# A change to a kernel

A Trainium2 kernel in raw Bass. Each change is traced through the code before it is run; then its result is given, and at the end why.

## The inputs

From the reference program:

~~~python
kernel_name = 'mk_adaln_attn_ffn_d1_seqx_r4_8f3e18'
~~~

The reference program's inputs, by name, type and shape:

~~~text
x: float32 [2, 1024, 256]
itok_Sx32_0_1023: int32 [1024, 32]
condB_uprev: float32 [2]
condB_tauraws: float32 [2]
cond_256: float32 [2, 64]
condB_bn2: float32 [2]
cond_1024: float32 [2, 256]
mask_SxS_bk0: bool [1024, 1024]
mask_Sx32_bk1: bool [1024, 32]
L0_cond_Wq: float32 [256, 256]
L0_cond_bq: float32 [256]
L0_cond_Wk: float32 [256, 256]
L0_cond_bk: float32 [256]
L0_cond_Wv: float32 [256, 256]
L0_cond_bv: float32 [256]
L0_cond_Wo: float32 [256, 256]
L0_cond_bo: float32 [256]
L0_attn_W_kqv: float32 [768, 256]
L0_attn_b_kqv: float32 [768]
L0_attn_W_proj: float32 [256, 256]
L0_attn_b_proj: float32 [256]
L0_cond2_tau_ctx: float32 []
L0_cond2_Wg: float32 [256, 512]
L0_cond2_bg: float32 [256]
L0_cond2_Wn1: float32 [64, 256]
L0_cond2_bn1: float32 [64]
L0_cond2_Wsoma: float32 [256, 256]
L0_cond2_bsoma: float32 [256]
L0_cond2_Wtemp: float32 [256, 256]
L0_cond2_btemp: float32 [256]
L0_cond2_Wout: float32 [256, 256]
L0_cond2_gamma: float32 [256]
L0_cond2_beta: float32 [256]
L0_ffn_router_w: float32 [8, 256]
L0_ffn_rg: float32 [8, 256, 1024]
L0_ffn_ru: float32 [8, 256, 1024]
L0_ffn_rd: float32 [8, 1024, 256]
L0_ffn_sg: float32 [256, 2048]
L0_ffn_su: float32 [256, 2048]
L0_ffn_sd: float32 [2048, 256]
~~~

## The kernel

This version passes the check below. Parts that the changes do not touch are left out, as marked.

~~~python
from contextlib import ExitStack
import concourse.bass as bass
from concourse import mybir
ALU = mybir.AluOpType
ACT = mybir.ActivationFunctionType
AX = mybir.AxisListType
F32 = mybir.dt.float32
BF16 = mybir.dt.bfloat16
F16 = mybir.dt.float16
U8 = mybir.dt.uint8
I32 = mybir.dt.int32
U32 = mybir.dt.uint32
P = 128
B, S, D, H = 2, 1024, 256, 16
DH = D // H
T = B * S
DC = D // P
NT = S // P
HALF = 512
NH = S // HALF
QUAD = 4
NQ = H // QUAD
HB = P // QUAD
K_SPARSE = 32
LAMBDA_MAX, ALPHA, SPARSE_THRESHOLD = 10.0, 5.0, 1.0
SCALE = 1.0 / DH ** 0.5
SPANS = P // K_SPARSE
SPAN = S // SPANS
GROUP = 32
GROUPS = SPAN // GROUP
N_PROB = 6
PARTS = 3
Q_PART = [0, 1, 2, 0, 1, 0]
K_PART = [0, 1, 0, 1, 0, 2]
ROWS = DH * len(Q_PART)
ROWS_M = ROWS + PARTS
NEG = -1e30
HUGE = 1e30
HN = D // 4
ND = 2
E, TOPK = 8, 2
I_R, I_S = 4 * D, 8 * D
CAP = max(int(1.25 * T / E), 1)
SLOTS = E * CAP
ZEROED = 5
TILES = 3
ROOM = TILES * P
PAIRS_OF = QUAD // 2
LEAD = 0.6
FIN_STEPS = 6
FIN_AT = (0, 1, 1, 3, 3, 5, 6, 7)
STACK_LOADS, LATER = 7, 4
EARLY_PRODUCTS = (4, 0)
DEN_FIRST = (8, 12)
PAUSE = ("pause",)
GAP = [PAUSE] * 8
POOL_UNITS = (0, 1, 3, 4, 5, 7)
PV_LAG = 4
SPLIT_FIRST, SPLIT_AT = (1, 1, 1), (1, 4, 5)
SETS_FIRST, SETS = 4, 2
TURNS = [*range(0, NT, 2), *range(1, NT, 2)]
HOTS, ROW_BUFS = 3, 4
BANKED = ("product", "v", "max", "turn", "y", "resid", "listed")
BANKS = 3
MIXED = ("n1", "mod", "gate", "soma", "temp", "tok", "hT")
STEPS_PER_COLUMN = 2
WEIGHT_KINDS = ("wabs", "wsum", "wsplit")
MIX_KINDS = (*MIXED, "mixprep", "ctx", "gated", "mul", "scan", "blend", "temporal", "inner", "stat", "ln", "hnorm", "square", "rms", "inv", "resid")
STAT_LAG = 3
BLOCKS, EARLY = 4, 2
BLOCK_AT = (1, 3, 0, 2)
RAW_AT = (0, 2)
EXPONENT = 0x7F800000
TOP = 2.0 ** 14
PAIRED = ((0, 0), (0, 1), (1, 0))
EARLY_AT = {0: (0.12, 0.2, 0.3, 0.4), 1: (0.42, 0.62, 0.72, 0.82)}
COLUMNS_S, COLUMNS_R = I_S // P, I_R // P
CHUNKS = T // HALF
TPC = HALF // P
FAR = 1e5
LN_EPS = 1e-5
RMS_EPS = 1.1920928955078125e-07
CF = dict(ident=(0, P), sel_num=(P, 2 * P), sel_den=(3 * P, 2 * P), iota_e=(5 * P, E), slot_e=(5 * P + E, E))
CF_W = 5 * P + 2 * E
CB = dict(ident=(0, P), neg_qk=(P, P), neg_kq=(2 * P, P), before=(3 * P, P), ones=(4 * P, P), iota=(5 * P, P))
CB_W = 6 * P
CB_AT = dict(ident=0, neg_qk=HALF, before=HALF + P, ones=HALF + 2 * P, iota=HALF + 3 * P)
JOBS = [(att, b, q) for att, b in ((0, 0), (0, 1), (1, 0), (1, 1)) for q in range(NQ)]
class Signal:
    def __init__(self, handle, keys, step=1):
        self.handle, self.step = handle, step
        self.value = {k: (i + 1) * step for i, k in enumerate(keys)}
        self.total = len(self.value) * step
    def after(self, key):
        return self.handle, self.value[key]
    @property
    def end(self):
        return self.handle, self.total
class Psum:
    def __init__(self, tiles, full, empty, keys):
        self.tiles, self.full, self.empty = tiles, full, empty
        n = len(tiles)
        self.turn = {k: (i % n, i // n) for i, k in enumerate(keys)}
    def tile(self, key):
        return self.tiles[self.turn[key][0]]
    def filled(self, key):
        i, n = self.turn[key]
        return self.full[i], n + 1
    def emptied(self, key):
        i, n = self.turn[key]
        return self.empty[i], n + 1
    def vacant(self, key):
        i, n = self.turn[key]
        return self.empty[i], n
    def full_sem(self, key):
        return self.full[self.turn[key][0]]
    def empty_sem(self, key):
        return self.empty[self.turn[key][0]]
class Waits:
    def __init__(self, engine):
        self.engine, self.known = engine, {}
    def wait_ge(self, mark):
        handle, value = mark
        if value > self.known.get(id(handle), 0):
            self.known[id(handle)] = value
            self.engine.wait_ge(handle, value)
def to_pool(n, u):
    return JOBS[n][0] == 0 and u % 8 in POOL_UNITS
def place(n, u):
    if JOBS[n][0]:
        half, v = (0, u) if u < NT else (1, u - NT)
    else:
        half, v = divmod(u, PAIRS_OF * NT)
    return half, *divmod(v, PAIRS_OF)
def units_of(n):
    return 3 * NT if JOBS[n][0] else PAIRS_OF * NH * NT
def unit_at(n, half, kt, pair):
    return (half * NT if JOBS[n][0] else half * PAIRS_OF * NT) + kt * PAIRS_OF + pair
def first_of(n, half, kt):
    return max(kt * P - half * HALF, 0) if JOBS[n][0] else 0
def last_kt(n, half):
    return TPC * (half + 1) - 1 if JOBS[n][0] else NT - 1
def on_diagonal(n, half, kt):
    return JOBS[n][0] == 1 and kt >= half * TPC
def projection(att, b):
    return [("product", att, b, qk, mc, h) for qk in range(2) for mc in range(DC) for h in range(NH)]
def with_splits(plan, at):
    out, due = [], []
    for u in plan:
        out.append(u)
        if u[0] in BANKED:
            due = [(wait - 1, part) for wait, part in due]
            out += [part for wait, part in due if wait == 0]
            due = [(wait, part) for wait, part in due if wait]
        if u[0] == "product":
            due += [(wait, (part, *u[1:])) for wait, part in zip(at, ("second", "middle", "third"))]
    return out + [part for _, part in sorted(due, key=lambda z: z[0])]
def maxima(n):
    causal = JOBS[n][0] == 1
    return [("max", n, h, qt, half) for h in range(QUAD) for qt in range(NT) for half in range(NH)
            if not causal or half * HALF < (qt + 1) * P]
def max_width(u):
    _, n, _, qt, half = u
    return min((half + 1) * HALF, (qt + 1) * P if JOBS[n][0] else S) - half * HALF
def finish(n):
    return [("fin", n, k) for k in range(FIN_STEPS)]
def mix_stages(b):
    def products(name, *key):
        return [(name, b, *key, h) for h in range(NH)]
    gates = [("ctx", b, 0), products("n1"), ("ctx", b, 1), PAUSE]
    gates.append([u for d in range(ND) for u in products("mod", d)] + products("gate", 0))
# ... lines 172 to 177 left out
    traces += [("inner", b, mc) for mc in range(DC)]
    tokens, tiles = [], range(b * NT, (b + 1) * NT)
    for t in range(b * NT, (b + 1) * NT + STAT_LAG):
        tokens += [("tok", b, t)] if t in tiles else []
        tokens += [("stat", b, t - STAT_LAG)] if t - STAT_LAG in tiles else []
    tokens += [("ln", b), PAUSE, PAUSE] + [("hnorm", b, g) for g in range(NT // TPC)] + [PAUSE] * 3
    tokens += [("hT", b, g, c) for g in range(NT // TPC) for c in range(DC)]
    return gates, traces, tokens + [("square", b), PAUSE, PAUSE, PAUSE, ("rms", b)]
def flat(units):
    return [v for u in units for v in (u if isinstance(u, list) else [u]) if v != PAUSE]
def mix_plan(b):
    plan = []
    for u in [u for stage in mix_stages(b) for u in stage if u != PAUSE]:
        if u[0] in ("scan", "temporal", "stat") and plan[-1][0] in ("mul", "blend", "tok"):
            plan[-1] = [plan[-1], u]
        else:
            plan.append(u)
    return plan
STAGES = {0: lambda: [("mixprep",)] + mix_stages(0)[0], 1: lambda: mix_stages(0)[1], 2: lambda: mix_stages(0)[2]}
def halves(chains, n=4):
    return [[z for u in part for z in (u, PAUSE, PAUSE)] for part in (chains[:n], chains[n:])]
def spread(items, lo, hi, cost):
    total = sum(cost(u) for u in items)
    at, out = 0.0, []
    for u in items:
        out.append((lo + (hi - lo) * at / total, u))
        at += cost(u)
    return out
def cut(items, share, cost):
    total, at, k = sum(cost(u) for u in items), 0.0, 0
    while k < len(items) and at + cost(items[k]) / 2 < share * total:
        at += cost(items[k])
        k += 1
    return items[:k], items[k:]
def max_cost(u):
    return 120 + max_width(u) if u[0] == "max" else 0 if u[0].endswith("load") else 900
def with_tables(steps):
    out = []
    for t in range(NT):
        out.append(("kb", 1, t))
        if t + 2 < NT:
            out.append(("kb_load", 1, t + 2))
        out += [u for u in steps if u[3] == t]
    return out
def max_stream(n):
    def of_job(m):
        if m >= len(JOBS):
            return []
        return with_tables(maxima(m)) if JOBS[m] == (0, 1, 0) else maxima(m)
    mine, after = of_job(n + 1), of_job(n + 2)
    if n:
        mine = cut(mine, 1 - LEAD, max_cost)[1]
    after = cut(after, 1 - LEAD, max_cost)[0]
    out = spread(mine, 0, LEAD, max_cost) if mine else []
    if n + 1 < len(JOBS):
        steps = finish(n + 1) + [None] + [("turn", n + 1)]
        out += [(LEAD + FIN_AT[k] / units_of(n), u) for k, u in enumerate(steps) if u]
    return out + (spread(after, LEAD, 1, max_cost) if after else [])
def first_plan():
    products = sorted(projection(0, 0), key=lambda u: u[4])
    n = len(products) // 2
    plan = products[:n]
    for g in range(GROUPS):
        plan += [("count", g)] + products[n + g:n + g + 1]
    plan = with_splits(plan, SPLIT_FIRST)
    stored = plan.index(("third", *products[n - 1][1:]))
    plan = plan[:stored + 1] + [("stack", 0)] + plan[stored + 1:] + [("lam",)]
    rows = [(0, t, half) for half in range(NH) for t in range(NT)]
    tables = [[("kw", *k), ("kw_sum", *k)] + [("kw_load", *z) for z in rows[i + 2:i + 3]] for i, k in enumerate(rows)]
    for t in range(NT):
        tables[NT - 2 + t].append(("count_store", t))
    for h in range(NH):
        tables[-2 - h].append(("x1", h))
    plan += [("kw_load", *k) for k in rows[:2]]
    steps = maxima(0)
    for k, t in enumerate(TURNS):
        plan += [("turn_count", t), ("kb", 0, t)] + [u for u in steps if u[2:4] == (0, t)]
        if k >= 2:
            plan += tables.pop(0)
    for k, u in enumerate([u for u in steps if u[2]]):
        plan.append(u)
        if k % 4 == 0 and tables:
# ... lines 260 to 263 left out
def outputs(att, b):
    return [("y" if att == 0 else "resid", b, mc, half) for mc in range(DC) for half in range(NH)]
def behind_job(n):
    att, b, q = JOBS[n]
    loads, units = [], []
    if n == 1:
        loads += [("late_loads",), ("kb_load", 1, 0), ("kb_load", 1, 1)]
# ... lines 271 to 277 left out
    if q % 2 and n + 1 < len(JOBS):
        gap, later = (stage[:len(stage) // 2], stage[len(stage) // 2:]) if stage else (GAP, GAP)
        loads.insert(0, ("num", att, b, q // 2))
        units += [PAUSE] * (LATER if (att, q) == (1, 1) else 0) + gap + [("inv", att, b, q // 2)] + later + [("times", att, b, q // 2)]
    else:
        units += stage
    if q == NQ - 1 and n + 1 < len(JOBS):
        units += GAP + outputs(att, b)
    return loads, units
def weight_units(name, k):
    zs = range(1 if name == "r" else 2)
    return [("wabs", name, k, z) for z in zs], [("wsum", name, k)], [("wsplit", name, k, z) for z in zs]
def early_weights(opened):
    out = [(opened + 0.03 * j, 2, j, units) for j, units in enumerate(weight_units("r", 0))]
    for k, at in EARLY_AT.items():
        for j, units in enumerate([[("ffnload", k)], *weight_units("s", k)]):
            out.append((opened + (1 - opened) * at[j], 3 + k, j, units))
    return out
def attention_plan():
    plan = []
    extras, more = halves(projection(0, 1))
    late, behind, begun = [], [], -1
    queue = [(n, u) for n in range(len(JOBS)) for u in range(units_of(n))]
    for i in range(len(queue) + PV_LAG):
# ... lines 302 to 305 left out
        if n != begun:
# ... lines 307 to 311 left out
            ends = [sum(cost[:k + 1]) / sum(cost) for k in range(last)]
            opened = ends[PV_LAG] if n else 0
            loads = [("stack", n + 2)] if n + 2 < len(JOBS) else []
            if n:
                front, units = behind_job(n - 1)
                loads += front
                extras += units
                if JOBS[n - 1][0] == 0 and JOBS[n - 1][2] == NQ - 1:
                    one, more = halves(projection(1, JOBS[n - 1][1]), EARLY_PRODUCTS[JOBS[n - 1][1]])
                    extras += one
            steps = [(opened + (0.9 - opened) * k / len(extras), 0, k, f) for k, f in enumerate(extras)]
            steps += [(at, 1, k, f) for k, (at, f) in enumerate(max_stream(n))]
            if n == len(JOBS) - 1:
                steps += early_weights(opened)
            steps = [(at, f) for at, _, _, f in sorted(steps)]
            extras, more = more, []
        if u == (PV_LAG + 1 if n else 0):
# ... lines 329 to 332 left out
        now = []
        while steps and (u >= last - 1 or steps[0][0] < ends[u]):
            now.append(steps.pop(0)[1])
        plan += flat(now[:1])
        if i < len(queue):
            plan.append(("score", n, u))
        if 0 < i <= len(queue):
            m, v = queue[i - 1]
            if JOBS[m][0] == 0 and not to_pool(m, v):
                plan.append(("weigh", m, v))
        plan += flat(now[1:])
        if i >= PV_LAG:
            m, v = queue[i - PV_LAG]
# ... lines 346 to 355 left out
    plan.append(("o", len(JOBS) - 1, 1))
    return first_plan() + with_splits(flat(plan), SPLIT_AT)
def route_plan(b):
    return [("logit", b), ("soft", b), ("pick", b)] + [PAUSE] * (4 * b) + [("pos", b), ("slots", b), ("send", b)]
def shared_plan(tc, others, at=None):
    plan = []
    for i in range(COLUMNS_S):
        plan.append(("gu", "s", tc, i))
        plan += at.get(i, []) if at else []
        if i:
            plan.append(("down", "s", tc, i - 1))
        for _ in range(STEPS_PER_COLUMN):
            if others:
                plan += flat([others.pop(0)])
    return plan + [("resT", tc), ("down", "s", tc, COLUMNS_S - 1)]
def expert_units(x):
    absolute, total, split = weight_units("e", x)
    return {0: absolute[:1], 1: absolute[1:], 2: total, 3: split[:1], 4: split[1:], 5: [("eload", x + 1)] * (x + 1 < E)}
def tail_plan():
    last, route = (1, 1, NQ // 2 - 1), route_plan(0)
    others = [("num", *last), *route[:3], ("inv", *last), *route[3:5], ("times", *last), *route[5:], PAUSE]
    others += [outputs(1, 1)[k:k + NH] for k in (0, NH)] + mix_plan(1)
    blocks = {}
    for k, i in ((EARLY, 1), (EARLY + 1, 6)):
        for j, units in enumerate(weight_units("s", k)):
            blocks[i + j] = units
        blocks[i + 2] = blocks[i + 2] + [("ffnload", k + 1)] * (k + 1 < BLOCKS)
    plan = [("ffnload", EARLY)] + shared_plan(0, others, blocks) + shared_plan(1, others) + flat(others)
    plan += [("eload", 0), ("down_load", 0), ("down_load", 1)]
    plan += shared_plan(2, route_plan(1), {i + COLUMNS_S - COLUMNS_R: z for i, z in expert_units(0).items()}) + [("fetch", 0)]
    for x in range(E):
        ahead = expert_units(x + 1) if x + 1 < E else {}
        for i in range(COLUMNS_R):
            plan.append(("gu", "e", x, i))
            plan += ahead.get(i, [])
            if i:
                plan.append(("down", "e", x, i - 1))
            if i == 3 and x + 1 < E:
                plan.append(("fetch", x + 1))
        plan.append(("down", "e", x, COLUMNS_R - 1))
        if x + 2 < E:
            plan.append(("down_load", x + 2))
        plan.append(("eout", x))
    tiles = [(t, k) for t in range(B * NT) for k in range(TOPK)]
    last = B * NT - TPC
    plan += [("gather", t) for t in range(AHEAD)]
    others = [PAUSE] * 4
    for t in range(B * NT):
        others += [[("combine", t), ("gather", t + AHEAD)] if t + AHEAD < B * NT else ("combine", t)]
    plan += shared_plan(CHUNKS - 1, others) + flat(others)
    return plan + [("total", t) for t in range(last, B * NT, 2)]
AHEAD = 4
def build(nc, A, out):
    with ExitStack() as ctx:
        def sem(name):
            return ctx.enter_context(nc.semaphore(name))
        def signal(name, keys, step=1):
            return Signal(sem(name), keys, step)
        def sb(name, shape, dt=F32, scope=None):
            return (scope or ctx).enter_context(nc.sbuf_tensor("sb_" + name, shape, dt))
        def dram(name, shape, dt):
            return nc.dram_tensor(name, shape, dt, kind="Internal").ap()
        def chunks(ap):
            return ap.rearrange("(c p) m -> p c m", p=P)
# ... lines 420 to 426 left out
        ATT = attention_plan()
        TAIL = tail_plan()
        PLAN = ATT + TAIL
        def of(*kinds):
            return [u for u in PLAN if u[0] in kinds]
        wide = [ctx.enter_context(nc.psum_tensor(f"wide{i}", [P, 2 * HALF], F32)) for i in range(3)]
        bank = [ctx.enter_context(nc.psum_tensor(f"bank{i}", [P, HALF], F32)) for i in range(2)]
        pv_bank, third = wide[2][:, 0:HALF], wide[2][:, HALF:2 * HALF]
        def tail_uses():
            keys = []
            for u in TAIL:
                if u[0] in (*MIXED, "resid", "logit", "pos", "wsum"):
                    keys.append(u)
                elif u[0] == "fetch":
                    keys += [("xT", u[1], c) for c in range(DC)]
            return keys
        def score_uses():
            return of("count", "turn_count", "score", "gu")
        banked = [u for u in ATT if u[0] in BANKED + MIXED + ("wsum",)]
        BK = Psum(bank + [third], [sem(f"bank_full{i}") for i in range(BANKS)],
                  [sem(f"bank_empty{i}") for i in range(BANKS)], banked)
        BT = Psum(bank, [sem(f"tail_full{i}") for i in range(2)], [sem(f"tail_empty{i}") for i in range(2)], tail_uses())
        SC = Psum(wide[:2], [sem(f"wide_full{i}") for i in range(2)], [sem(f"wide_empty{i}") for i in range(2)],
                  score_uses())
        PV = Psum([pv_bank], [None], [sem("pv_empty")], [u[1:] for u in of("o")])
        ACC = Psum(wide[2:], [None], [sem("acc_empty")], [("acc", *u[1:3]) for u in of("down") if u[3] == 0])
        def ring(u):
            return BK if u in BK.turn else BT
        cf = sb("const_f32", [P, P + 2 * E])
        cb = sb("const_bf16", [P, 2 * HALF], BF16)
        F = dict(ident=cf[:, 0:P], iota_e=cf[:, P:P + E], slot_e=cf[:, P + E:P + 2 * E])
        C = {k: cb[:, a:a + P] for k, a in CB_AT.items()}
# ... lines 459 to 466 left out
        def carve(*shape, rows=P):
            n = 1
            for k in shape:
                n *= k
            piece = pool_of_words[0:rows, carved[0]:carved[0] + n]
            carved[0] += n
            return piece.rearrange("p (a b) -> p a b", b=shape[1]) if len(shape) > 1 else piece
# ... lines 474 to 489 left out
        WEIGHTS = {u[1:]: i for i, u in enumerate(of("wsum"))}
# ... lines 491 to 494 left out
        got = [w[:, c] for w in (w_soma, w_temp, w_g) for c in range(w.shape[1])]
        assert AHEAD == len(got) // TOPK
        bias = sb("bias", [P, NT, S], BF16)
        h_tok = bias[:].rearrange("p a t -> p (a t)").bitcast(F32).rearrange("p (t n) -> p t n", n=D)
# ... lines 499 to 507 left out
        def s1(name, shape, dt=F32):
            return sb(name, shape, dt, ph1)
# ... lines 510 to 558 left out
        SPLIT = {
# ... lines 560 to 571 left out
        def s2(name, shape, dt=F32):
            return sb(name, shape, dt, ph2)
        COLS, ROWS_B = I_S // BLOCKS, COLUMNS_S // BLOCKS
        w_ffn = s2("ffn", [P, BLOCKS, 3, DC * COLS])
        ws16 = [[w_ffn[:, k, z].bitcast(F16).rearrange("p (s c m) -> p s c m", s=2, c=DC) for z in range(2)] for k in BLOCK_AT]
        wsd = [w_ffn[:, k, 2].rearrange("p (i n) -> p i n", n=D) for k in BLOCK_AT]
        sil = s2("sil", [P, 2, HALF])
        act_s = s2("act_s", [P, 3, HALF])
        best_f = s2("best_f", [P, B * NT, TOPK])
        lmax = s2("lmax", [P, B * NT])
        pick = s2("pick", [P, TOPK, B * NT, E])
        mask = s2("mask", [P, B * NT, E], BF16)
        before = s2("before", [P, B * NT + 1, E], BF16)
        far = s2("far", [P, B * NT, E])
        slot = s2("slot", [P, TOPK, B * NT])
        slot_w = s2("slot_w", [P, TOPK, B * NT], U32)
        slot_r = s2("slot_r", [P, TOPK, B * NT], U32)
        gain = s2("gain", [P, TOPK, B * NT])
# ... lines 590 to 595 left out
        def big_at(k, n):
            return big[:, k * S:(k + n) * S]
        act_e = big_at(12, 3)[:, 0:I_R // P * ROOM].rearrange("p (i n) -> p i n", n=ROOM)
        def columns_of(ap):
            return [ap[:, c] for c in range(ap.shape[1])]
# ... lines 601 to 603 left out
        MIX = [dict(ctx=in_y1, gate=in_gate, gated=in_gate, tr=[in_y1, in_gate], soma=in_hT, mod=in_hT, h1=in_gate[0][0:HN],
# ... lines 605 to 607 left out
        def w_slot(k):
            o = 3 * 2 * S * k
            g, u, dn = (big[:, o + j * 2 * S:o + (j + 1) * 2 * S] for j in range(3))
            return (*(z.bitcast(F16).rearrange("p (s c m) -> p s c m", s=2, c=DC) for z in (g, u)),
                    dn.rearrange("p (i n) -> p i n", i=I_R // P))
        expert_w = [w_slot(0), w_slot(1)]
        def raw_of(name, k, z):
            if name == "r":
                return w_rt
            if name == "e":
                return xT[:, :, 0:S] if z else pool_of_words[:, 0:DC * I_R].rearrange("p (c m) -> p c m", c=DC)
            piece = w_ffn[:, RAW_AT[z], 2] if k < EARLY else fetched[:, z * DC * COLS:(z + 1) * DC * COLS]
            return piece.rearrange("p (c m) -> p c m", c=DC)
        def parts_of(name, k, z):
            return w_rt16 if name == "r" else expert_w[k % 2][z] if name == "e" else ws16[k][z]
        def scale_of(name, k, z):
            return w_scale[:, WEIGHTS[name, k], z:z + 1]
        def gain_of(of_, x, i, z):
            key = WEIGHTS[("s", i // ROWS_B) if of_ == "s" else ("e", x)]
            return w_gain[:, key, z:z + 1]
# ... lines 628 to 641 left out
        PRODUCTS = {ab: [u for u in of("product") if u[1:3] == ab] for ab in ((0, 0), (0, 1), (1, 0), (1, 1))}
        SET = {u[1:]: i % len(SPLIT[ab]) for ab, us in PRODUCTS.items() for i, u in enumerate(us)}
# ... lines 644 to 653 left out
        PAIRS = [u[1:] for u in of("num")]
# ... lines 655 to 712 left out
        OUT_TILES = [u[1] for u in of("combine") if u[1] < B * NT - TPC] + [u[1] + k for u in of("total") for k in range(2)]
        done = signal("store_out", OUT_TILES, 16)
        V = {ab: [u for u in of("v") if u[1:3] == ab] for ab in ((0, 0), (0, 1), (1, 0), (1, 1))}
        LAST_PV = {n: [u for u in of("pv") if u[1] == n][-1] for n in range(len(JOBS))}
# ... lines 717 to 721 left out
        def heads_of(ap):
            return ap.rearrange("p (g t) -> p g t", g=PAIRS_OF)
        def prob_tile(key):
            return heads_of(prob[:, prob_at[key] % N_PROB, :])
        def weight_of(n, u):
            half, kt, _ = place(n, u)
            return weight[:, kt, half * HALF:(half + 1) * HALF].unsqueeze(1).broadcast_to([P, PAIRS_OF, HALF])
        def weight_ready(n, u):
            half, kt, _ = place(n, u)
            return weight_made(JOBS[n][1], kt, half)
        def weight_made(b, kt, half):
            return BK.emptied(("listed", b, kt, half)) if b else weight_p.after((b, kt, half, "sum"))
        def prob_vacant(key):
            i = prob_at[key] - N_PROB
            if i < 0:
                return ([z.end for z in count_qk_done] + [count_kq_done.end, weight_p.end, SC.filled(("turn_count", TURNS[-1]))] +
                        parts_stored(0, 0))
            return [pvdone.after(prob_use[i])]
        OUTS = {(att, b): [u for u in of("resid" if att else "y") if u[1] == b] for att in range(2) for b in range(B)}
        KWS = [u[1:] for u in of("kw")]
        MAXES = {n: [u for u in of("max") if u[1] == n] for n in range(len(JOBS))}
        TOKS = of("tok")
        NORMED = {(b, g): (("hnorm", b, g), "shift") for b in range(B) for g in range(NT // TPC)}
        IN_JUNK = {u: i for i, u in enumerate([u for u in of("max") if JOBS[u[1]][0] == 0 or u[3] // TPC == u[4]])}
        JUNKED = list(IN_JUNK)
        COUNTED = ("count", GROUPS - 1)
        def parts_stored(att, b, mcs=range(DC)):
            last = {SET[u[1:]]: u for u in PRODUCTS[att, b] if u[4] in mcs}
            return [parts_done[k].after((*u[1:], PARTS - 1)) for k, u in last.items()]
        def unit_ready(n, u):
            if on_diagonal(n, *place(n, u)[0:2]):
                return capped_p.after((n, u))
            return weigh_p.after((n, u)) if to_pool(n, u) else SC.emptied(("score", n, u))
        def down_done(kind, x, i):
            final = (COLUMNS_S if kind == "s" else COLUMNS_R) - 1
            return acc_done.after((kind, x)) if i == final else down_done_p.after(("down", kind, x, i))
        attention_done = [BK.emptied(u) for u in banked[-BANKS:]] + [PV.emptied((len(JOBS) - 1, NH - 1))]
        mixer_done = [ring(TOKS[-1]).filled(TOKS[-1]), mix_d.end, ln_d.after((("square", B - 1), NT - 1))]
        GUS = of("gu")
        GU = {u: i for i, u in enumerate(GUS)}
        GUS_S = [u for u in GUS if u[1] == "s"]
        SHARED = {u: i for i, u in enumerate(GUS_S)}
# ... lines 764 to 766 left out
        def _(e):
            w = Waits(e)
            def fetch_in(name, dst, src):
                e.dma_start(dst, src).then_inc(load[name].handle, 16)
# ... lines 771 to 780 left out
            def load_block(k):
                if k:
                    for z in range(2):
                        w.wait_ge(low_d.after(("wsplit", "s", k - 1, z)))
                for z, name in enumerate(("sg", "su")):
                    e.dma_start(raw_of("s", k, z), chunks(A[name])[:, :, k * COLS:(k + 1) * COLS]
                                ).then_inc(raw_in["s", z].handle, 16)
                e.dma_start(wsd[k], chunks(A["sd"])[:, k * ROWS_B:(k + 1) * ROWS_B]).then_inc(ffn_in[k].handle, 16)
# ... lines 789 to 840 left out
                    def all_parts(qk, n_parts):
                        return parts[att, b, qk, 0:n_parts].rearrange("p d h t -> (p d) h t")[:, heads]
                    def one_part(qk, part):
                        return parts[att, b, qk, part][:, heads].rearrange("d h t -> d (h t)")
# ... lines 845 to 934 left out
            for u in TAIL:
# ... lines 936 to 948 left out
                elif kind == "down_load":
# ... lines 950 to 953 left out
                    else:
                        w.wait_ge(down_done("e", x - 2, COLUMNS_R - 1))
                    e.dma_start(expert_w[x % 2][2], chunks(A["rd"][x])).then_inc(expert_in[x % 2].handle, 16)
                elif kind in ("num", "inv"):
                    division(u)
                elif kind == "fetch":
# ... lines 960 to 964 left out
                    for z in range(2):
                        w.wait_ge(low_d.after(("wsplit", "s", BLOCKS - 1, z)))
                    rows = slots_in[x * CAP:(x + 1) * CAP, :]
                    e.dma_start(xg[:, x % 2, 0:2], rows[0:2 * P, :].rearrange("(t p) n -> p t n", p=P)
# ... lines 969 to 977 left out
                elif kind == "combine" and u[1] in OUT_TILES[0:-TPC]:
                    t = u[1]
                    w.wait_ge(comb_d.after((t, TOPK - 1)))
                    e.dma_start(out[t * P:(t + 1) * P, :], y[:, t]).then_inc(done.handle, 16)
                elif kind == "total":
# ... lines 983 to 987 left out
        def _(e):
# ... lines 989 to 1000 left out
            def times(u):
                w.wait_ge(num_in[u[3]].after((*u[1:], 2 * QUAD - 1)))
                w.wait_ge(inv_in.after((*u[1:], 2 * QUAD - 1)))
                e.tensor_tensor(o_norm[:, u[3]], o_norm[:, u[3]], inv_b, ALU.mult).then_inc(times_p.handle, 1)
# ... lines 1005 to 1044 left out
            for u in TAIL:
                if u == ("eload", 0):
                    for z in range(2):
                        w.wait_ge(low_d.after(("wsplit", "s", BLOCKS - 1, z)))
                    e.memset(xg[CAP - 2 * P:P, :, TILES - 1], 0.0).then_inc(padded.handle, 1)
                    w.wait_ge(padded.after("rows"))
# ... lines 1051 to 1080 left out
        def _(e):
# ... lines 1082 to 1095 left out
            def act_out(u, dst, fn, bias_):
                h = u[-1]
                w.wait_ge(ring(u).filled(u))
                e.activation(dst[:, h * HALF:(h + 1) * HALF], ring(u).tile(u)[0:dst.shape[0]], fn,
                             bias=bias_).then_inc(ring(u).empty_sem(u), 1)
            def mix(u):
# ... lines 1102 to 1133 left out
                elif kind == "tok":
                    w.wait_ge(ring(u).filled(u))
                    e.activation(h_tok[:, u[2]], ring(u).tile(u)[:, 0:D], ACT.Copy).then_inc(ring(u).empty_sem(u), 1)
# ... lines 1137 to 1140 left out
                elif kind == "hT":
# ... lines 1142 to 1144 left out
                    e.activation(hT[b][:, 0, c, g * HALF:(g + 1) * HALF], ring(u).tile(u)[:], ACT.Copy,
# ... lines 1146 to 1150 left out
            def weight_high(u):
                _, name, k, z = u
                w.wait_ge(scale_d.after((("wsum", name, k), "scale")))
                if name == "e" and k >= 2:
                    w.wait_ge(SC.filled(("gu", "e", k - 2, COLUMNS_R - 1)))
                elif name == "e":
                    for mark in mixer_done:
                        w.wait_ge(mark)
                e.activation(parts_of(name, k, z)[:, 0], raw_of(name, k, z), ACT.Copy,
                             scale=scale_of(name, k, z)).then_inc(high_a.handle, 1)
            for u in ATT:
                kind = u[0]
                if kind == "product":
# ... lines 1164 to 1183 left out
                    e.activation(val, BK.tile(u)[:], ACT.Identity, bias=bcol[:, 2 * att + qk, mc:mc + 1], scale=scale)
                    e.activation(hi, BK.tile(u)[:], ACT.Identity, bias=bcol[:, 2 * att + qk, mc:mc + 1],
# ... lines 1186 to 1189 left out
                elif kind == "count":
                    g = u[1]
                    w.wait_ge(SC.filled(u))
                    e.activation(counts.rearrange("p k (s t) -> p s k t", s=SPANS)[:, :, :, g * GROUP:(g + 1) * GROUP],
                                 SC.tile(u)[:].rearrange("p (t s k) -> p s k t", s=SPANS, k=NT),
# ... lines 1195 to 1215 left out
                elif kind == "turn_count":
# ... lines 1217 to 1222 left out
                    e.activation(count_row[k % ROW_BUFS], SC.tile(u)[:, 0:HALF].bitcast(BF16),
# ... lines 1224 to 1249 left out
                elif kind == "score":
                    _, n, v = u
                    first = first_of(n, *place(n, v)[0:2])
                    sc, p = heads_of(SC.tile(u)[:]), prob_tile(u[1:])
# ... lines 1254 to 1260 left out
                elif kind == "turn":
# ... lines 1262 to 1265 left out
                    e.activation(mrow[:, 0], BK.tile(u)[0:PARTS * QUAD].bitcast(BF16),
# ... lines 1267 to 1274 left out
                elif kind == "y":
# ... lines 1276 to 1282 left out
                    e.activation(y1[:, mc, half * HALF:(half + 1) * HALF], BK.tile(u)[:], ACT.Identity,
# ... lines 1284 to 1290 left out
            for u in TAIL:
# ... lines 1292 to 1300 left out
                elif kind == "gu":
# ... lines 1302 to 1306 left out
                    e.activation(sil[:, i % 2, 0:n], SC.tile(u)[:, 0:n], ACT.Silu,
                                 scale=gain_of(*u[1:], 0)).then_inc(silu_a.handle, 1)
                elif kind == "down" and u[1] == "s" and u[3] == COLUMNS_S - 1 and u[2] + 1 < CHUNKS:
                    tc = u[2]
                    acc = ACC.tile(("acc", "s", tc))
# ... lines 1312 to 1316 left out
                elif kind == "fetch":
                    x = u[1]
                    for c in range(DC):
                        w.wait_ge(BT.filled(("xT", x, c)))
                        if x >= 2:
                            w.wait_ge(SC.filled(("gu", "e", x - 2, COLUMNS_R - 1)))
                        e.activation(xgT[:, x % 2, 0, c], BT.tile(("xT", x, c))[:, 0:CAP], ACT.Copy,
                                     scale=h_scale[:, 0:1]).then_inc(turned_a.handle, 1)
        @block.vector
        def _(e):
# ... lines 1327 to 1373 left out
            def emptied(*u):
                return ring(u).emptied(u)
            def mix(u):
# ... lines 1377 to 1509 left out
                elif kind == "hT":
# ... lines 1511 to 1513 left out
                    e.scalar_tensor_tensor(out=hT[b][:, 1, c, cols], in0=ring(u).tile(u)[:], scalar=h_scale[:, 0:1],
# ... lines 1515 to 1518 left out
                elif kind == "resid":
# ... lines 1520 to 1522 left out
                    e.scalar_tensor_tensor(out=o, in0=ring(u).tile(u)[:], scalar=bcol[:, 5, mc:mc + 1], in1=o, op0=ALU.add,
                                           op1=ALU.add).then_inc(ring(u).empty_sem(u), 1)
            def weights(u):
# ... lines 1526 to 1534 left out
                elif kind == "wsum":
# ... lines 1536 to 1539 left out
                    e.tensor_scalar(t, ring(u).tile(u)[:, 0:n], 1e-30, None, ALU.max).then_inc(ring(u).empty_sem(u), 1)
# ... lines 1541 to 1555 left out
            for u in ATT:
# ... lines 1557 to 1574 left out
                elif kind == "v":
# ... lines 1576 to 1582 left out
                    e.tensor_tensor(v_aug[:, kt, :, 0:DH], BK.tile(u)[:, 0:D].rearrange("p (h d) -> p h d", h=H),
                                    bv[:, att, :].rearrange("p (h d) -> p h d", h=H),
                                    ALU.add).then_inc(BK.empty_sem(u), 1)
                elif kind == "max":
# ... lines 1587 to 1594 left out
                    if u not in IN_JUNK:
                        e.tensor_reduce(acc, BK.tile(u)[:, 0:hi - lo], AX.X, ALU.max).then_inc(BK.empty_sem(u), 1)
# ... lines 1597 to 1600 left out
                    if att:
                        e.tensor_tensor_reduce(
                            out=junk[:, i % 2, 0:hi - lo], in0=BK.tile(u)[:, 0:hi - lo], in1=above[:, HALF - (hi - lo):],
# ... lines 1604 to 1606 left out
                    e.tensor_tensor_reduce(
                        out=junk[:, i % 2, 0:hi - lo], in0=BK.tile(u)[:, 0:hi - lo], in1=bias[:, qt, lo:hi], scale=1.0, scalar=-3e38,
# ... lines 1609 to 1628 left out
                elif kind == "listed":
# ... lines 1630 to 1632 left out
                    e.tensor_tensor(o, BK.tile(u)[:], o, ALU.add).then_inc(BK.empty_sem(u), 1)
                elif kind == "weigh":
# ... lines 1635 to 1641 left out
                    e.scalar_tensor_tensor(out=p, in0=heads_of(SC.tile(key_)[:]), scalar=HUGE, in1=weight_of(n, v),
# ... lines 1643 to 1648 left out
            for u in TAIL:
# ... lines 1650 to 1654 left out
                elif kind == "fetch":
                    x = u[1]
                    for c in range(DC):
                        key_ = ("xT", x, c)
                        w.wait_ge(turned_a.after(key_))
                        e.scalar_tensor_tensor(out=xgT[:, x % 2, 1, c], in0=BT.tile(key_)[:, 0:CAP], scalar=h_scale[:, 0:1],
                                               in1=xgT[:, x % 2, 0, c], op0=ALU.mult, op1=ALU.subtract
                                               ).then_inc(BT.empty_sem(key_), 1)
                elif kind == "logit":
# ... lines 1664 to 1668 left out
                    e.tensor_tensor(lg, BT.tile(u)[:, 0:NT * E].rearrange("p (t x) -> p t x", t=NT),
# ... lines 1670 to 1676 left out
                elif kind == "pick":
# ... lines 1678 to 1688 left out
                    w.wait_ge(route_d.after((b, "best")))
                    e.tensor_copy(best_f[:, ts], best[:, ts, 0:TOPK]).then_inc(sr, 1)
                    e.tensor_reduce(gsum[:, ts], top8[:, ts, 0:TOPK], AX.X, ALU.add).then_inc(sr, 1)
                    w.wait_ge(route_d.after((b, "sum")))
                    e.reciprocal(gsum[:, ts], gsum[:, ts]).then_inc(sr, 1)
# ... lines 1694 to 1706 left out
                elif kind == "slots":
                    b = u[1]
                    ts = slice(b * NT, (b + 1) * NT)
                    pos = BT.tile(("pos", b))[:, 0:NT * E].rearrange("p (t x) -> p t x", t=NT)
# ... lines 1711 to 1725 left out
                elif kind == "gu":
# ... lines 1727 to 1729 left out
                    gu = SC.tile(u)
# ... lines 1731 to 1734 left out
                    else:
                        dst = act_e[:, i, 0:CAP]
                        if x:
                            w.wait_ge(down_done("e", x - 1, COLUMNS_R - 1))
                        else:
                            for mark in mixer_done:
# ... lines 1741 to 1744 left out
                elif kind == "eout":
                    x = u[1]
                    acc = ACC.tile(("acc", "e", x))
# ... lines 1748 to 1773 left out
                elif kind == "total":
                    t, k = u[1], u[1] % TPC
                    acc = ACC.tile(("acc", "s", CHUNKS - 1))
                    w.wait_ge(comb_d.after((t + 1, TOPK - 1)))
                    w.wait_ge(acc_done.after(("s", CHUNKS - 1)))
                    e.tensor_tensor(y[:, t:t + 2], acc[:, k * D:(k + 2) * D].rearrange("p (t n) -> p t n", t=2),
                                    y[:, t:t + 2], ALU.add).then_inc(total_d.handle, 1)
        @block.tensor
        def _(e):
            w = Waits(e)
            def output(u):
                _, b, mc, half = u
                att = int(u[0] == "resid")
                w.wait_ge(load["wproj" if att else "wo"].end)
                for c in range(DC):
                    w.wait_ge(times_p.after((att, b, c)))
                w.wait_ge(ring(u).vacant(u))
                for c in range(DC):
                    i = e.matmul(ring(u).tile(u)[:], wo[:, c, mc * P:(mc + 1) * P],
                                 o_norm[:, c, half * HALF:(half + 1) * HALF], start=(c == 0), stop=(c == DC - 1))
                i.then_inc(ring(u).full_sem(u), 1)
            def product(u, K, wt, src, rows=P):
                h = u[-1]
                w.wait_ge(ring(u).vacant(u))
                for k in range(K):
                    i = e.matmul(ring(u).tile(u)[0:rows], wt(k), src(k)[:, h * HALF:(h + 1) * HALF], start=(k == 0),
                                 stop=(k == K - 1))
                i.then_inc(ring(u).full_sem(u), 1)
            def mix(u):
# ... lines 1803 to 1822 left out
                elif kind == "tok":
# ... lines 1824 to 1826 left out
                    for c in range(DC):
                        i = e.matmul(ring(u).tile(u)[:, 0:D], m["soma"][c][:, t % NT * P:(t % NT + 1) * P], w_out[:, c],
                                     start=(c == 0), stop=(c == DC - 1))
                    i.then_inc(ring(u).full_sem(u), 1)
                else:
# ... lines 1832 to 1835 left out
                    for k in range(TPC):
                        i = e.transpose(ring(u).tile(u)[:, k * P:(k + 1) * P],
                                        h_tok[:, b * NT + TPC * g + k, c * P:(c + 1) * P], F["ident"])
                    i.then_inc(ring(u).full_sem(u), 1)
            def total(u):
                _, name, k = u
                n = 1 if name == "r" else 2
                w.wait_ge(abs_d.after(("wabs", name, k, n - 1)))
                w.wait_ge(ring(u).vacant(u))
                e.matmul(ring(u).tile(u)[:, 0:n], C["ones"], w_max[:, WEIGHTS[name, k], 0:n], start=True,
                         stop=True).then_inc(ring(u).full_sem(u), 1)
            for u in ATT:
# ... lines 1848 to 1850 left out
                elif kind == "product":
# ... lines 1852 to 1861 left out
                    for c in range(DC):
                        i = e.matmul(BK.tile(u)[:], w_kqv[:, c, col:col + P], src[:, c, h * HALF:(h + 1) * HALF],
                                     start=(c == 0), stop=(c == DC - 1))
                    i.then_inc(BK.full_sem(u), 1)
                elif kind == "v":
# ... lines 1867 to 1876 left out
                    for c in range(DC):
                        i = e.matmul(BK.tile(u)[:, 0:D], src[c][:, kt * P:(kt + 1) * P], w_kqv[:, c, 2 * D:3 * D],
                                     start=(c == 0), stop=(c == DC - 1))
                    i.then_inc(BK.full_sem(u), 1)
                elif kind == "listed":
# ... lines 1882 to 1884 left out
                    e.matmul(BK.tile(u)[:], keep[:], listed_w[u[2] % 2], start=True, stop=True).then_inc(BK.full_sem(u), 1)
                elif kind == "count":
                    g = u[1]
                    acc = SC.tile(u)
# ... lines 1889 to 1894 left out
                elif kind == "turn_count":
                    turned = SC.tile(u)[:, 0:HALF].bitcast(BF16)
# ... lines 1897 to 1901 left out
                elif kind == "max":
# ... lines 1903 to 1905 left out
                    bk = BK.tile(u)
# ... lines 1907 to 1911 left out
                elif kind == "turn":
                    n = u[1]
                    out_rows = BK.tile(u)[0:PARTS * QUAD].bitcast(BF16)
# ... lines 1915 to 1920 left out
                elif kind == "score":
# ... lines 1922 to 1924 left out
                    sc = SC.tile(u)
# ... lines 1926 to 1961 left out
            for u in TAIL:
# ... lines 1963 to 1972 left out
                elif kind == "logit":
# ... lines 1974 to 1979 left out
                    for t in range(NT):
                        for k, (c, hp, wp) in enumerate(terms):
                            i = e.matmul(BT.tile(u)[:, t * E:(t + 1) * E], hT[b][:, hp, c, t * P:(t + 1) * P],
                                         w_rt16[:, wp, c], start=(k == 0), stop=(k == len(terms) - 1))
                    i.then_inc(BT.full_sem(u), 1)
                elif kind == "pos":
                    b = u[1]
                    bk = BT.tile(u)
# ... lines 1988 to 1993 left out
                elif kind == "gu":
                    _, of_, x, i = u
                    n = HALF if of_ == "s" else CAP
                    gu = SC.tile(u)
# ... lines 1998 to 2021 left out
                elif kind == "down":
                    _, of_, x, i = u
                    acc = ACC.tile(("acc", of_, x))
# ... lines 2025 to 2035 left out
                    else:
# ... lines 2037 to 2039 left out
                        for t in range(TILES):
                            m = e.matmul(acc[:, t * D:(t + 1) * D], act_e[:, i, t * P:(t + 1) * P], wd_[:, i],
                                         start=(i == 0 and t % 2 == 0), stop=(i == COLUMNS_R - 1),
                                         skip_group_check=True)
                        m.then_inc((acc_done if i == COLUMNS_R - 1 else down_done_p).handle, 1)
                elif kind == "resT":
                    tc = u[1]
                    acc = ACC.tile(("acc", "s", tc))
# ... lines 2048 to 2052 left out
                elif kind == "fetch":
# ... lines 2054 to 2056 left out
                    for c in range(DC):
                        key_ = ("xT", x, c)
                        w.wait_ge(BT.vacant(key_))
                        for t in range(TILES):
                            m = e.transpose(BT.tile(key_)[:, t * P:(t + 1) * P], xg[:, x % 2, t, c * P:(c + 1) * P], F["ident"])
# ... lines 2062 to 2085 left out
    def by_span(m):
        return np.ascontiguousarray(m.reshape(SPANS, SPAN, K_SPARSE).transpose(0, 2, 1)).reshape(P, SPAN)
# ... lines 2088 to 2119 left out
def kernel(**inputs):
    import concourse.bacc as bacc
    import numpy as np
    from concourse.bass_utils import run_bass_kernel_spmd
    arrays = layout(inputs)
    nc = bacc.Bacc("TRN2", target_bir_lowering=False, num_devices=1)
    A = {k: nc.dram_tensor(k, v.shape, mybir.dt.from_np(v.dtype), kind="ExternalInput").ap()
         for k, v in arrays.items()}
    out = nc.dram_tensor("out", (T, D), F32, kind="ExternalOutput").ap()
    build(nc, A, out)
    r = run_bass_kernel_spmd(nc, [arrays], core_ids=[0])
    return np.asarray(r.results[0]["out"]).reshape(B, S, D)
~~~

## The check

Each version is built for the chip and then run in the instruction-level simulator with its race detector on. The run must end, and the outputs must be finite and agree with the reference within bounds. A version can fail by a data race, a semaphore race, a deadlock, NaN or inf, wrong values, a read of memory that it has not written, or a refusal by the build. The simulator fills memory that was never written with NaN and refuses most reads of bytes that still belong to an earlier tile.

## Change 1, to the kernel above

~~~diff
--- before.py
+++ after.py
@@ -73,7 +73,10 @@
 EXPONENT = 0x7F800000
 TOP = 2.0 ** 14
 PAIRED = ((0, 0), (0, 1), (1, 0))
-EARLY_AT = {0: (0.12, 0.2, 0.3, 0.4), 1: (0.42, 0.62, 0.72, 0.82)}
+EARLY_AT = (0.08, 0.16, 0.26, 0.36, 0.46, 0.6, 0.74)
+BLOCK_COLUMNS = {1: (0, 1, 2, 2, 3), 2: (3, 4, 5, 6, 7), 3: (7, 8, 9, 10, 11)}
+EXPERT_COLUMNS, FIRST_COLUMNS = (0, 1, 3, 4, 5), (6, 7, 9, 10, 12)
+DOWN_LAG = 2
 COLUMNS_S, COLUMNS_R = I_S // P, I_R // P
 CHUNKS = T // HALF
 TPC = HALF // P
@@ -287,12 +290,13 @@
 def weight_units(name, k):
     zs = range(1 if name == "r" else 2)
     return [("wabs", name, k, z) for z in zs], [("wsum", name, k)], [("wsplit", name, k, z) for z in zs]
+def weight_steps(name, k):
+    absolute, total, split = weight_units(name, k)
+    return [*absolute, *total, *split]
 def early_weights(opened):
     out = [(opened + 0.03 * j, 2, j, units) for j, units in enumerate(weight_units("r", 0))]
-    for k, at in EARLY_AT.items():
-        for j, units in enumerate([[("ffnload", k)], *weight_units("s", k)]):
-            out.append((opened + (1 - opened) * at[j], 3 + k, j, units))
-    return out
+    steps = [("ffnload", 0), *weight_steps("s", 0), ("ffnload", 1)]
+    return out + [(opened + (1 - opened) * at, 3, j, u) for j, (at, u) in enumerate(zip(EARLY_AT, steps))]
 def attention_plan():
     plan = []
     extras, more = halves(projection(0, 1))
@@ -362,41 +366,46 @@
     for i in range(COLUMNS_S):
         plan.append(("gu", "s", tc, i))
         plan += at.get(i, []) if at else []
-        if i:
-            plan.append(("down", "s", tc, i - 1))
+        if i >= DOWN_LAG:
+            plan.append(("down", "s", tc, i - DOWN_LAG))
         for _ in range(STEPS_PER_COLUMN):
             if others:
                 plan += flat([others.pop(0)])
+    plan += [("down", "s", tc, i) for i in range(COLUMNS_S - DOWN_LAG, COLUMNS_S - 1)]
     return plan + [("resT", tc), ("down", "s", tc, COLUMNS_S - 1)]
-def expert_units(x):
-    absolute, total, split = weight_units("e", x)
-    return {0: absolute[:1], 1: absolute[1:], 2: total, 3: split[:1], 4: split[1:], 5: [("eload", x + 1)] * (x + 1 < E)}
+def at_columns(columns, steps, then=()):
+    out = {}
+    for i, u in zip(columns, steps):
+        out.setdefault(i, []).append(u)
+    out[columns[-1]] += then
+    return out
+def expert_units(x, columns):
+    return at_columns(columns, weight_steps("e", x), [("eload", x + 1)] * (x + 1 < E))
 def tail_plan():
     last, route = (1, 1, NQ // 2 - 1), route_plan(0)
     others = [("num", *last), *route[:3], ("inv", *last), *route[3:5], ("times", *last), *route[5:], PAUSE]
     others += [outputs(1, 1)[k:k + NH] for k in (0, NH)] + mix_plan(1)
     blocks = {}
-    for k, i in ((EARLY, 1), (EARLY + 1, 6)):
-        for j, units in enumerate(weight_units("s", k)):
-            blocks[i + j] = units
-        blocks[i + 2] = blocks[i + 2] + [("ffnload", k + 1)] * (k + 1 < BLOCKS)
-    plan = [("ffnload", EARLY)] + shared_plan(0, others, blocks) + shared_plan(1, others) + flat(others)
+    for k, columns in BLOCK_COLUMNS.items():
+        for i, units in at_columns(columns, weight_steps("s", k), [("ffnload", k + 1)] * (k < BLOCKS - 1)).items():
+            blocks[i] = blocks.get(i, []) + units
+    plan = shared_plan(0, others, blocks) + shared_plan(1, others) + flat(others)
     plan += [("eload", 0), ("down_load", 0), ("down_load", 1)]
-    plan += shared_plan(2, route_plan(1), {i + COLUMNS_S - COLUMNS_R: z for i, z in expert_units(0).items()}) + [("fetch", 0)]
+    plan += shared_plan(2, route_plan(1), expert_units(0, FIRST_COLUMNS))
+    plan[-3:-3] = [("fetch", 0)]
     for x in range(E):
-        ahead = expert_units(x + 1) if x + 1 < E else {}
+        ahead = expert_units(x + 1, EXPERT_COLUMNS) if x + 1 < E else {}
         for i in range(COLUMNS_R):
             plan.append(("gu", "e", x, i))
             plan += ahead.get(i, [])
-            if i:
-                plan.append(("down", "e", x, i - 1))
+            if i >= DOWN_LAG:
+                plan.append(("down", "e", x, i - DOWN_LAG))
             if i == 3 and x + 1 < E:
                 plan.append(("fetch", x + 1))
-        plan.append(("down", "e", x, COLUMNS_R - 1))
+        plan += [("down", "e", x, i) for i in range(COLUMNS_R - DOWN_LAG, COLUMNS_R)]
         if x + 2 < E:
             plan.append(("down_load", x + 2))
         plan.append(("eout", x))
-    tiles = [(t, k) for t in range(B * NT) for k in range(TOPK)]
     last = B * NT - TPC
     plan += [("gather", t) for t in range(AHEAD)]
     others = [PAUSE] * 4
~~~

### Trace

1. The hunks in order.
- Constants: `EARLY_AT` becomes seven fractions. `BLOCK_COLUMNS`, `EXPERT_COLUMNS`, `FIRST_COLUMNS` and `DOWN_LAG = 2` are new.
- `weight_steps` is new. `early_weights` now covers, beside the router's weight units, block 0 and `("ffnload", 1)` only, which touches `w_ffn`, `raw_in`, `ffn_in` and the BK ring.
- `shared_plan`: `down` trails `gu` by two, touching `act_s` (3 slots), SC (2 tiles) and ACC.
- `at_columns` and `expert_units`: new placement of the expert weight units and `eload`.
- `tail_plan`: block 1's weight units enter the tail, blocks 2 and 3 are respaced, and `("ffnload", EARLY)` leaves the head. `fetch 0` moves ahead of the last downs, touching `xg`, `xgT` and the BT ring. Expert downs lag by two, touching `act_e`. The unused `tiles` goes.

2. Python shapes of the new lists. `steps` has ffnload 0, wabs 0 and 1, wsum, wsplit 0 and 1, ffnload 1: seven, matching seven fractions, so `zip` drops nothing. Sort keys `(at, 3, j, u)` differ in `j`, so units are never compared. Each `u` is a bare tuple, and `flat` wraps it as `[u]`. In `at_columns`, `out[columns[-1]] += then` extends a list by a list or by `()`. `weight_steps("e", 7)` gives five units and an empty `then`.

3. Does every block arrive before its first `gu`? `ROWS_B` is 16/4 = 4. Column by column in chunk 0:
- Column 0: wabs s1 z0. Column 1: wabs s1 z1. Column 2: wsum s1, wsplit s1 z0. Column 3: wsplit s1 z1, ffnload 2, wabs s2 z0. `gu` 4 is the first to need block 1.
- Columns 4, 5, 6: wabs s2 z1, wsum s2, wsplit s2 z0. Column 7: wsplit s2 z1, ffnload 3, wabs s3 z0. `gu` 8 needs block 2.
- Columns 8 to 11: wabs z1, wsum, wsplit, wsplit. `gu` 12 needs block 3.
Every split precedes its consumer in the list. Nothing is dropped where columns coincide, because `blocks[i] = blocks.get(i, []) + units` concatenates.

4. Raw staging memory. Blocks 0 and 1 stage in `w_ffn[:, RAW_AT[z], 2]`, slots 0 and 2. `BLOCK_AT = (1, 3, 0, 2)` makes those the `wsd` areas of blocks 2 and 3. Can ffnload 2 overwrite block 1's raw data before it is split, now that the split sits in the tail? `load_block(2)` waits `low_d.after(("wsplit", "s", 1, z))` for both z before its DMAs. `load_block(1)` likewise waits for block 0's splits, and ffnload 1 follows them in `steps`. For block 3, raw data goes to `fetched` after block 2's splits. The high parts are also finished with raw, as far as the printed lines show: the low part is taken from the high one, though its body in `weights` is left out. The overwrite is barred by the printed waits.

5. Slots 0 and 2 and `fetched` may share space with attention buffers. The attention wait around the tail's `ffnload` lies in a left-out stretch. `("ffnload", 2)` is still issued in TAIL, now later than before, and it is still the first tail load. Block 1's destination is slot 3, and its raw load stays in ATT as in the old plan, at fraction 0.74 instead of 0.42. Only ffnload 0 moves slightly earlier, 0.12 to 0.08. Its ATT guard is not visible; it lies after `opened` in both versions. This remains a small residue.

6. PSUM rings after wsum s1 changes side. `banked` is built from ATT and `tail_uses` from TAIL, both computed from the new plans. `ring(u)` looks in `BK.turn`, so `("wsum","s",1)` takes BT for the matmul, the reader and both semaphores alike. `attention_done` takes `banked[-BANKS:]`, three consecutive keys, which always cover the three banks. BT's order is plan order: between `gu` 1 and `gu` 4 come logit 0, then wsum s1, pos 0 and later wsum s2. All engines walk that one list. `WEIGHTS` is enumerated from `of("wsum")`, so scale columns follow too.

7. Could the sync queue block? In chunk 0, column 0 pops num and logit, column 1 soft and pick, column 2 inv and pos, column 3 slots and times. ffnload 2 stands behind num and inv on sync. The vector part of inv, at column 2, precedes the vector's `wabs s2 z0` at column 3, which waits for that load. The wait graph points backward in the plan, so no cycle appears. `division` itself is left out.

8. `DOWN_LAG` and `act_s`. The list reads gu0, gu1, gu2, down0, gu3, down1, and so on to gu15, down13, then down14, resT, down15. For gu3 the vector reuses slot 0, last read by down0. The tensor queue has down0 before gu3, and the Trainium skill states that matmuls start and complete in program order, so `SC.filled(gu3)` already lies past down0. An explicit wait on down0 would also be satisfiable. A middle trip, gu9 over down6: down6 follows gu8 and precedes gu9. At a chunk boundary gu(tc+1,0), shared index 16, takes slot 1, last used by index 13, whose down13 was issued after gu15. Three slots suffice for lag two.

9. Does SC (2 tiles) starve? gu2 needs gu0's tile emptied by scalar and vector. Neither requires down0 for this, since slots 0, 1 and 2 are distinct. For gu3 the vector's slot needs down0, which waits on the product of gu0. No loop forms.

10. ACC. The first down of a chunk now comes after gu2, later than before, and still follows the previous chunk's final down and its drain. Each group still ends down14, resT, down15, so `i == final` still selects `acc_done`. The key order of `down_done_p` is unchanged: 0, 1, 2, ascending.

11. Experts. Column 2 issues down0; after column 7 come down6 and down7, then `down_load x+2` and eout. `act_e` has eight columns, so no slot is reused inside an expert. The next expert waits `down_done("e", x - 1, COLUMNS_R - 1)`, already issued before its gu0. The `down_load` wait on expert x-2's last down also points backward. Weight units for x+1 are at 0, 1, 3, 4, 5, with eload x+2 after the second split. For k >= 2, `weight_high` waits for gu 7 of expert k-2, earlier in the list.

12. Expert 0 weights: wabs at columns 6 and 7, and splits at 10 and 12 of chunk 2, with eload 1 after the second. `weight_high` still loops over `mixer_done`. All of chunks 0 and 1 plus `flat(others)` stands before, so the mixer's units are issued earlier.

13. `plan[-3:-3] = [("fetch", 0)]`. The last three are down14, resT, down15, so fetch lands before down14. route_plan(1) holds 10 units, two per column, so send 1 is in column 4. The fetch DMA waits for block 3's splits, done in chunk 0. The transposes use BT, not ACC, so they do not touch the open accumulation group in `wide[2]`. Scalar's copy waits `BT.filled`, and vector waits `turned_a`. Does any part need down14 or later? None printed does. Do `xgT` or `xg` alias something chunk 2 still reads, such as `hT[1]`? Chunk 3 reads `hT[1]` after all experts, so `xgT` cannot lie there. Placement of `xg` and its first-use waits are partly left out, so this is the thinnest point.

14. Weighing: the list changes keep order, ring and signal tables derive from them, and slot reuse closes by printed waits or tensor order. The riskiest new access is fetch 0 writing `xg` and `xgT` under chunk 2's last downs; `w.wait_ge(low_d.after(("wsplit", "s", BLOCKS - 1, z)))` and the separate BT banks close what is visible. If it fails, an alias race from the earlier fetch or earlier ffnload 0 is the likeliest form. The forecast is a pass.

Verdict before the run: it passes the check (chance of passing: 80 in 100).

### Result

The version passed the check. It also gave the right result on a Trainium2 chip.

## Why change 1 passed

A near version deadlocked:

~~~text
DeadlockException: Deadlock detected!
simulate(): machine quiescent with 6 timeline(s) still parked — deadlock:
  Core 0: DVE waits for SP, SP waits for DVE.
  Core 0: DVE is stuck at I-8005 (Reciprocal, kernel.py:1527): load_den (Sem165) is 896 and must be >= 1024. SP I-951 (DMACopy, kernel.py:810) would add 16, but comes 4 instructions after I-946, where SP is stuck; 7 more instructions would add to it.
  Core 0: SP is stuck at I-946 (DMACopy, kernel.py:795): dve_weight_low (Sem139) is 4 and must be >= 5. DVE I-8010 (TensorScalarPtr, kernel.py:1563) would add 1, but comes 3 instructions after I-8005, where DVE is stuck; 20 more instructions would add to it.
[cut]
~~~

From that version to this one:

~~~diff
--- before.py
+++ after.py
@@ -388,7 +388,7 @@
     blocks = {}
     for k, columns in BLOCK_COLUMNS.items():
-        for i, units in at_columns(columns, weight_steps("s", k), [("ffnload", k + 1)] * (EARLY <= k < BLOCKS - 1)).items():
+        for i, units in at_columns(columns, weight_steps("s", k), [("ffnload", k + 1)] * (k < BLOCKS - 1)).items():
             blocks[i] = blocks.get(i, []) + units
-    plan = [("ffnload", EARLY)] + shared_plan(0, others, blocks) + shared_plan(1, others) + flat(others)
+    plan = shared_plan(0, others, blocks) + shared_plan(1, others) + flat(others)
     plan += [("eload", 0), ("down_load", 0), ("down_load", 1)]
     plan += shared_plan(2, route_plan(1), expert_units(0, FIRST_COLUMNS))
~~~

The easiest break is a cycle between SP and the Vector queue. Block 1's splits now run in chunk 0 of the tail: `wsplit` z0 in column 2, z1 in column 3. `load_block(2)` waits for both through `w.wait_ge(low_d.after(("wsplit", "s", k - 1, z)))`. The Vector queue reaches z1 only after `inv` in column 2, and `inv` needs loads that SP issues.

`[("ffnload", k + 1)] * (k < BLOCKS - 1)` puts `("ffnload", 2)` in column 3, right after z1. SP therefore handles `num` (column 0) and `inv` (column 2) first.

The near version kept `[("ffnload", EARLY)]` at the head of the tail. SP stopped at I-946 with `dve_weight_low` at 4, needing 5: one split for `r`, two for block 0, then z0 of block 1; z1 would be the fifth. DVE stood at the Reciprocal I-8005 with `load_den` at 896 of 1024. The missing 128 is eight increments of 16, from SP I-951 and seven more, all behind I-946.

The rule is in the code and the message: each queue stops at an unmet wait, so a load may not precede, on SP, the loads needed by the Vector work that releases it.

The trace in hindsight. The forecast was right. Step 7 came closest: it places `ffnload 2` behind `num` and `inv` on SP. It tests the wait of `wabs s2 z0` on that load, but not the load's own wait on `wsplit` s1 z1, which step 4 had quoted; its "no cycle appears" is right.

Step 5: "it is still the first tail load" is false; SP's `num` and `inv` work precedes it, and it is only the first tail `ffnload`. Step 6: "between `gu` 1 and `gu` 4 come logit 0" is false; logit 0 follows `gu` 0 in column 0, and `wsum` s2 is in column 5.

Steps 4, 5, 7 and 13 rested partly on left-out lines. The simulator and chip results settle the alias doubts about `xg` and the earlier `ffnload 0` for this version.

To carry over. When weight splits move behind other work in a fixed plan, check that the load waiting on them is issued after every load on the same queue that the Vector work ahead of those splits needs.
